# A change to a kernel

A Trainium2 kernel in Tile for eight cores. Each change is traced through the code before it is run; then its result is given, and at the end why.

## The reference

~~~python
import numpy as np
import jax
import jax.numpy as jnp
def _softmax(x, axis=-1):
    return jax.nn.softmax(x, axis=axis)
def _gelu(x):
    return jax.nn.gelu(x, approximate=True)
def _silu(x):
    return jax.nn.silu(x)
def _sigmoid(x):
    return jax.nn.sigmoid(x)
def _layernorm(x, axis=-1, eps=1e-05):
    m = jnp.mean(x, axis=axis, keepdims=True)
    v = jnp.var(x, axis=axis, keepdims=True)
    return (x - m) / jnp.sqrt(v + eps)
def _scatter_add(tgt, idx, src, axis=0):
    return tgt.at[idx].add(src)
def _segment_sum(src, seg, n):
    return jax.ops.segment_sum(src, seg, n)
kernel_name = 'mk_sandwich_d1_jaxref_r4_a9b903'
def setup_float32(seed: int=0):
    np.random.seed(seed)
    _w = jnp.asarray
    def _L0_attn_setup():
        import jax, jax.numpy as jnp
        import numpy as np
        N_HEADS = 16
        WINDOW = 64
        GLOBAL_IDX = np.array([0])
        def _global_local_mask(seq_len):
            i = jnp.arange(seq_len)[:, None]
            j = jnp.arange(seq_len)[None, :]
            g = jnp.asarray(GLOBAL_IDX)
            row_global = jnp.isin(jnp.arange(seq_len), g)
            allowed = (jnp.abs(i - j) <= WINDOW) | row_global[:, None] | row_global[None, :]
            return allowed
        key = jax.random.key(0)
        ks = jax.random.split(key, 9)
        B, S, D = (1, 512, 256)
        w = 0.02
        return {'x': jax.random.normal(ks[0], (B, S, D), jnp.float32), 'Wq': jax.random.normal(ks[1], (D, D), jnp.float32) * w, 'bq': jnp.zeros((D,), jnp.float32), 'Wk': jax.random.normal(ks[2], (D, D), jnp.float32) * w, 'bk': jnp.zeros((D,), jnp.float32), 'Wv': jax.random.normal(ks[3], (D, D), jnp.float32) * w, 'bv': jnp.zeros((D,), jnp.float32), 'Wo': jax.random.normal(ks[4], (D, D), jnp.float32) * w, 'bo': jnp.zeros((D,), jnp.float32)}
    _L0_attn_in = _L0_attn_setup()
    def _L0_ffn_setup():
        import jax, jax.numpy as jnp
        import numpy as np
        B, N, D = (4, 512, 256)
        SPARSITY = 0.01
        key = jax.random.key(0)
        k1, k2, k3 = jax.random.split(key, 3)
        x = jax.random.normal(k1, (B, N, D), dtype=jnp.float32)
        spatial = jax.random.normal(k2, (D, D), dtype=jnp.float32) * 0.02
        freq = jnp.fft.fft(spatial, axis=-1)
        k = int(D * SPARSITY)
        mag = jnp.abs(freq)
        kth = jax.lax.top_k(mag, k)[0][:, -1:]
        w_sparse = jnp.where(mag >= kth, freq, 0.0 + 0j)
        bias = jax.random.normal(k3, (D,), dtype=jnp.float32) * 0.01
        return {'x': x, 'w_freq_real': jnp.real(w_sparse).astype(jnp.float32), 'w_freq_imag': jnp.imag(w_sparse).astype(jnp.float32), 'bias': bias}
    _L0_ffn_in = _L0_ffn_setup()
    _d = {'L0_attn_x': _L0_attn_in['x'], 'L0_attn_Wq': _L0_attn_in['Wq'], 'L0_attn_bq': _L0_attn_in['bq'], 'L0_attn_Wk': _L0_attn_in['Wk'], 'L0_attn_bk': _L0_attn_in['bk'], 'L0_attn_Wv': _L0_attn_in['Wv'], 'L0_attn_bv': _L0_attn_in['bv'], 'L0_attn_Wo': _L0_attn_in['Wo'], 'L0_attn_bo': _L0_attn_in['bo'], 'L0_ffn_w_freq_real': _L0_ffn_in['w_freq_real'], 'L0_ffn_w_freq_imag': _L0_ffn_in['w_freq_imag'], 'L0_ffn_bias': _L0_ffn_in['bias']}
    _x0 = _d['L0_attn_x']
    _d['L0_attn_x'] = jax.random.normal(jax.random.fold_in(jax.random.key(0), 1), (1, 4096, 256), dtype=_x0.dtype)
    del _x0
    return _d
def reference_float32(L0_attn_x, L0_attn_Wq, L0_attn_bq, L0_attn_Wk, L0_attn_bk, L0_attn_Wv, L0_attn_bv, L0_attn_Wo, L0_attn_bo, L0_ffn_w_freq_real, L0_ffn_w_freq_imag, L0_ffn_bias):
    def _L0_attn_ref(x, Wq, bq, Wk, bk, Wv, bv, Wo, bo):
        import jax, jax.numpy as jnp
        import numpy as np
        N_HEADS = 16
        WINDOW = 64
        GLOBAL_IDX = np.array([0])
        def _global_local_mask(seq_len):
            i = jnp.arange(seq_len)[:, None]
            j = jnp.arange(seq_len)[None, :]
            g = jnp.asarray(GLOBAL_IDX)
            row_global = jnp.isin(jnp.arange(seq_len), g)
            allowed = (jnp.abs(i - j) <= WINDOW) | row_global[:, None] | row_global[None, :]
            return allowed
        B, S, D = x.shape
        H = N_HEADS
        Dh = D // H
        scale = Dh ** (-0.5)
        q = (x @ Wq + bq).reshape(B, S, H, Dh)
        k = (x @ Wk + bk).reshape(B, S, H, Dh)
        v = (x @ Wv + bv).reshape(B, S, H, Dh)
        scores = jnp.einsum('bqhd,bkhd->bhqk', q, k) * scale
        allowed = _global_local_mask(S)
        scores = jnp.where(allowed[None, None], scores, -jnp.inf)
        attn = jax.nn.softmax(scores, axis=-1)
        out = jnp.einsum('bhqk,bkhd->bqhd', attn, v).reshape(B, S, D)
        return out @ Wo + bo
    def _L0_ffn_ref(x, w_freq_real, w_freq_imag, bias):
        import jax, jax.numpy as jnp
        import numpy as np
        B, N, D = (4, 512, 256)
        SPARSITY = 0.01
        w = jax.lax.complex(w_freq_real, w_freq_imag)
        x_freq = jnp.fft.fft(x, axis=-1)
        y_freq = jnp.einsum('bnd,do->bno', x_freq, w)
        y = jnp.real(jnp.fft.ifft(y_freq, axis=-1))
        return y + bias
    x = L0_attn_x
    x = x + _layernorm(_L0_attn_ref(_layernorm(x, axis=-1), L0_attn_Wq, L0_attn_bq, L0_attn_Wk, L0_attn_bk, L0_attn_Wv, L0_attn_bv, L0_attn_Wo, L0_attn_bo), axis=-1)
    x = x + _layernorm(_L0_ffn_ref(_layernorm(x, axis=-1), L0_ffn_w_freq_real, L0_ffn_w_freq_imag, L0_ffn_bias), axis=-1)
    return x
_drawn_inputs = setup_float32
def setup_float32(seed=0):
    import zlib
    import numpy as np
    out = dict(_drawn_inputs(seed))
    spreads = {'L0_attn_bq': (0.0, 0.8),
     'L0_attn_bk': (0.0, 0.8),
     'L0_attn_bv': (0.0, 0.1),
     'L0_attn_bo': (0.0, 0.1)}
    factors = {'L0_attn_Wq': 7.05, 'L0_attn_Wk': 6.71, 'L0_ffn_bias': 7.063}
    for name, (base, spread) in spreads.items():
        noise = np.random.default_rng([zlib.crc32(name.encode()), seed]).standard_normal(out[name].shape)
        drawn = base * np.exp(spread * noise) if base else spread * noise
        out[name] = jnp.asarray(drawn.astype(out[name].dtype))
    for name, factor in factors.items():
        out[name] = (out[name] * factor).astype(out[name].dtype)
    return out
def setup_inputs():
    return {k: jnp.asarray(v).astype(jnp.bfloat16) for k, v in setup_float32(0).items()}
def reference(**inputs):
    out = reference_float32(**{k: v.astype(jnp.float32) for k, v in inputs.items()})
    return jax.tree.map(lambda v: v.astype(jnp.bfloat16), out)
~~~

## The kernel

This version passes the check below. Parts that the changes do not touch are left out, as marked.

~~~python
import numpy as np
import ml_dtypes
import concourse.bass as bass
import concourse.tile as tile
from concourse import mybir
from concourse.libnrt import PhysicalAddress
from concourse.replica_groups import get_dma_mask_from_physical, logical_to_physical_core_id
F32 = mybir.dt.float32
BF = mybir.dt.bfloat16
I32 = mybir.dt.int32
OP = mybir.AluOpType
AF = mybir.ActivationFunctionType
AX = mybir.AxisListType
ENG = mybir.EngineType
D = 256
H = 16
EPS = 1e-5
SCALE = 0.25
VSCALE = 2.0**-20
REC_LIMIT = 1e36
def input_shard_spec():
    return {}
def _bf(a):
    return np.ascontiguousarray(a.astype(ml_dtypes.bfloat16))
def _consts():
    p = np.arange(128)
    kk = (p % 64)[:, None]
    f = np.arange(64)[None, :]
    mask_l = (f >= kk).astype(np.float32)
    mask_r = (f <= kk).astype(np.float32)
    ident = np.eye(128, dtype=np.float32)
    hm = np.zeros((128, 2, 16), np.float32)
    for c in range(2):
        hm[p, c, c * 8 + p // 16] = 1.0
    sel = np.zeros((128, 16), np.float32)
    sel[p, p % 16] = 1.0
    dmask = np.zeros((128, 256), np.float32)
    for h in range(16):
        dmask[h, 16 * h : 16 * h + 16] = 1.0
    ob = np.zeros((128, 32), np.float32)
    ob[0:64, 0:16] = 1.0
    ob[64:128, 16:32] = 1.0
    e0 = np.zeros((128, 512), np.float32)
    e0[0, :] = 1.0
    cb = np.concatenate(
        [ident, mask_l, mask_r, hm.reshape(128, 32), sel, dmask, ob, e0], axis=1
    )
    evn = ((p % 32) < 16).astype(np.float32)[:, None]
    cf = np.concatenate([evn, 1.0 - evn], axis=1)
    tab = np.ones((8, 128, 12), np.float32)
    tab[0, :, 0] = 0.0
    tab[0, 0, 1] = 0.0
# ... lines 53 to 64 left out
    dft = dft.reshape(4, 2, 128, 256).transpose(0, 2, 1, 3)
    eye16 = np.zeros((128, 16), np.float32)
    eye16[p % 16 == p, :] = np.eye(16, dtype=np.float32)
    cf = np.concatenate([np.repeat(cf[None], 8, 0), tab, np.repeat(eye16[None], 8, 0)], axis=2)
    cf = np.ascontiguousarray(cf, np.float32).view(ml_dtypes.bfloat16)
    cb = np.repeat(_bf(cb)[None], 8, 0)
    cb = np.ascontiguousarray(np.concatenate([cf, cb], axis=2))
    r, c = np.arange(128)[:, None], np.arange(256)[None, :]
    band = (c - r >= 0) & (c - r <= 128)
    sm = np.stack([band & (c > 64), band, band & (c < 192)], axis=1)
    return cb, cf.shape[2], _bf(dft), _bf(np.where(sm, 0.0, -1e30))
class _Rec:
    def __init__(self, real, ready):
        self.real = real
        self.ops = []
        self.merge = True
        self.ready = ready
        self.boost = 0.0
        self.live = False
        self.rel = 0.0
    def engine(self, name):
        rec = self
        class _E:
            def __getattr__(self, meth):
                def call(*a, **k):
                    if rec.live:
                        return getattr(rec.real[name], meth)(*a, **k)
                    rec.add(name, meth, a, k)
                return call
        return _E()
    def brk(self):
        self.merge = False
    @staticmethod
    def region(ap):
        sz = mybir.dt.size(ap.dtype) // 2 if hasattr(mybir.dt, "size") else (2 if ap.dtype == F32 else 1)
        (ps, pn), rest = ap.ap[0], ap.ap[1:]
        p0 = ap.offset // ps
        off = ap.offset % ps if ps else ap.offset
        idx = np.array([off], np.int64)
        for st, n in rest:
            if st == 0 or n == 1:
                continue
            idx = (idx[:, None] + (np.arange(n) * st)[None, :]).ravel()
        if sz == 2:
            idx = np.concatenate([idx * 2, idx * 2 + 1])
        if "PSUM" in str(ap.space):
            idx = np.unique(idx // 1024)
        return ap.tensor.name, p0 // 16, (p0 + pn + 15) // 16, idx
    @staticmethod
    def is_ap(v):
        return hasattr(v, "start_partition") and hasattr(v, "ap")
    def cost(self, eng, meth, out, a, k):
        n = int(np.prod(out.shape[1:]))
        psum = "PSUM" in str(out.space) or any(self.is_ap(v) and "PSUM" in str(v.space) for v in a)
        if eng == "PE":
            if out.shape[0] <= 64 and n > 16:
                return n * 0.19 + 2
            return n * 0.5 + 20
# ... lines 123 to 150 left out
    def add(self, eng, meth, a, k):
        aps = [v for v in a if self.is_ap(v)]
        outs = []
        if "out" in k:
            outs.append(k["out"])
            ins_ = aps
        else:
            outs.append(aps[0])
            ins_ = aps[1:]
        if "accum_out" in k:
            outs.append(k["accum_out"])
        ins_ = ins_ + [v for n, v in k.items() if n not in ("out", "accum_out") and self.is_ap(v)]
        real = self.real[eng]
        dur = self.cost(eng, meth, outs[0], a, k)
        cols = 0.0
        if eng == "PE":
            mv = k["rhs"] if "rhs" in k else ins_[-1]
            cols = int(np.prod(mv.shape[1:])) * mv.shape[0] / 128.0
        self.put(eng, lambda: getattr(real, meth)(*a, **k), ins_, outs, dur, cols=cols)
    def put(self, eng, fn, reads, writes, dur, lat=None, cols=0.0):
        rd = [self.region(v) for v in reads]
        wr = [self.region(v) for v in writes]
        last = self.ops[-1] if self.ops else None
        if eng == "PE" and self.merge and last is not None and last["eng"] == "PE" and last["wr"][0][0] == wr[0][0] and last["tag"] == wr[0][0]:
            last["fns"].append(fn)
            last["rd"] += rd
            last["wr"] += wr
            last["dur"] += dur
            last["cols"] += cols
        else:
            self.ops.append(dict(eng=eng, fns=[fn], rd=rd, wr=wr, dur=dur + (40 if eng == "PE" else 0), lat=lat, tag=wr[0][0] if wr else None, boost=self.boost, cols=cols, rel=self.rel))
        self.merge = True
    def deps(self):
        wmap, readers = {}, {}
        W = 16384
        for i, o in enumerate(self.ops):
            d = set()
            for nm, a, b, idx in o["rd"]:
                m = wmap.get(nm)
                if m is not None:
                    d.update(np.unique(m[a:b][:, idx]).tolist())
            for nm, a, b, idx in o["rd"]:
# ... lines 193 to 210 left out
            o["dep"] = d
            o["r0"] = max([o["rel"]] + [self.ready.get(nm, 0.0) for nm, *_ in o["rd"]])
    def schedule(self):
        self.deps()
        ops = self.ops
        n = len(ops)
        succ = [[] for _ in range(n)]
        for i, o in enumerate(ops):
            for j in o["dep"]:
                succ[j].append(i)
        HOP = {"PE": 200.0, "ACT": 150.0, "DVE": 140.0, "Pool": 150.0}
        def hop(i, j):
            if ops[i]["lat"] is not None:
                return ops[i]["lat"]
            if ops[i]["eng"] == "PE" and ops[j]["eng"] == "PE":
                return 0.0
            return HOP[ops[i]["eng"]]
        cp = [0.0] * n
        for i in range(n - 1, -1, -1):
            cp[i] = ops[i]["dur"] + max([0.0] + [hop(i, j) + cp[j] for j in succ[i]])
        prio = [cp[i] + ops[i]["boost"] for i in range(n)]
        left = [len(o["dep"]) for o in ops]
        rdy = [o["r0"] for o in ops]
        free = {e: 6400.0 if e == "Pool" else 0.0 for e in HOP}
        avail = {e: [] for e in HOP}
        for i in range(n):
            if left[i] == 0:
                avail[ops[i]["eng"]].append(i)
        order = []
        while len(order) < n:
            best = None
            for e, lst in avail.items():
                if not lst:
                    continue
                t = max(free[e], min(rdy[i] for i in lst))
                if best is None or t < best[0]:
                    best = (t, e)
            t, e = best
            i = max((i for i in avail[e] if rdy[i] <= t + 1e-6), key=lambda i: (prio[i], -i))
            avail[e].remove(i)
            free[e] = t + ops[i]["dur"]
            ops[i]["t"] = t
            order.append(i)
            for j in succ[i]:
                rdy[j] = max(rdy[j], free[e] + hop(i, j))
                left[j] -= 1
                if left[j] == 0:
                    avail[ops[j]["eng"]].append(j)
        self.span = max(free.values())
        return order
    def issue(self):
        for i in self.schedule():
            for f in self.ops[i]["fns"]:
                f()
def kernel(tc, ins, outs):
    nc = tc.nc
    SR, GR = nc.scalar, nc.gpsimd
    out = outs[0].rearrange("o s d -> (o s) d")
    x = ins["L0_attn_x"].rearrange("o s d -> (o s) d")
    cb_np, ncf, dft_np, sm_np = _consts()
    cb_d = nc.inline_tensor(cb_np, name="k_cb")
# ... lines 272 to 276 left out
    ):
        bigs = [pm.tile([128, 2, 512], F32, name=f"big{i}") for i in range(2)]
        ms = {n: pm.tile([128, 512], F32, name="m_" + n) for n in ("uv", "po", "py", "pt")}
# ... lines 280 to 282 left out
        def big(name):
            nbig[0] += 1
            return bigs[nbig[0] % 2][:]
        def ps(name, tag, shape, dt=F32):
            v = ms[tag][:] if tag in ("uv", "po", "py", "pt") else ms[tag]
            if dt == BF:
                v = v.bitcast(BF)
            f = int(np.prod(shape[1:]))
            v = v[0 : shape[0], 0:f]
            if len(shape) == 3:
                v = v.rearrange("p (a b) -> p a b", a=shape[1])
            elif len(shape) == 4:
                v = v.rearrange("p (a b c) -> p a b c", a=shape[1], b=shape[2])
            return v
        ntile = [0]
        live_tiles = {}
        def wkt(shape, dt, name):
            if rec_.live:
                if name not in live_tiles:
                    live_tiles[name] = sb.tile(list(shape), dt, name="live_" + name)
                return live_tiles[name]
            ntile[0] += 1
            return sb.tile(list(shape), dt, name=f"{name}_{ntile[0]}")
        pid = nc.sync.partition_id()
        xmA = sb.tile([128, 2, 256], BF, name="xmA")
        xmB = sb.tile([128, 2, 256], BF, name="xmB")
        xm = [xmB[:, 0, :], xmB[:, 1, :], xmA[:, 0, :], xmA[:, 1, :]]
        xh = sb.tile([128, 256], BF, name="xh")
        x0 = sb.tile([1, 256], BF, name="x0")
        cbt = sb.tile([128, cb_np.shape[2]], BF, name="cb")
        cft = cbt[:, 0:ncf].bitcast(F32)
        cf = cft[:, 0:2]
        tab = cft[:, 2:24]
        eye16 = cft[0:16, 24:40]
        cb = cbt[:, ncf:]
        dft = sb.tile([128, 2, 2, 256], BF, name="dft")
        dfn = sb.tile([128, 2, 256], BF, name="dfn")
        cen = sb.tile([128, 2, 256], BF, name="cen")
        w4 = {n: sb.tile([128, 2, 256], BF, name=n) for n in ("Wq", "Wk", "Wv", "Wo", "wr", "wi")}
        rows = sb.tile([128, 4, 256], BF, name="rows")
        BO = sb.tile([128, 256], BF, name="BO")
        BI = sb.tile([128, 256], BF, name="BI")
        BIB = sb.tile([128, 256], BF, name="BIB")
        PG = sb.tile([128, 512], BF, name="PG")
        V0B = sb.tile([128, 256], BF, name="V0B")
        VB = sb.tile([128, 10, 8, 32], BF, name="VB")
        R0 = sb.tile([16, 8, 130], F32, name="R0")
        def wload(eng, n, key):
            eng.dma_start(w4[n][:], ins[key].rearrange("(c p) n -> p c n", p=128))
        KB = 1000.0
# ... lines 333 to 336 left out
        V, S, G, T = (rec_.engine(e) for e in ("DVE", "ACT", "Pool", "PE"))
        ready[V0B[:].tensor.name] = 6500.0
        xv = lambda st, n: x[bass.ds(st, n), :]
        zt = sb.tile([128, 256], BF, name="zt")
        nc.vector.memset(zt[:].bitcast(F32), 0.0)
        nc.vector.memset(rows[:].bitcast(F32), 0.0)
        wload(SR, "Wk", "L0_attn_Wk")
# ... lines 344 to 354 left out
        GR.dma_start(x0[:], x[0:1, :])
        for i, n in enumerate(("attn_bq", "attn_bv", "attn_bo", "ffn_bias")):
            GR.dma_start(rows[0:1, i, :], ins["L0_" + n].rearrange("(o n) -> o n", o=1))
        GR.dma_start(dfn[:], dft_d[2])
# ... lines 359 to 362 left out
        for t_ in (BO, BI):
            G.memset(t_[:].bitcast(F32), 0.0)
        ident = cb[:, 0:128]
        mask_l = cb[:, 128:192]
        mask_r = cb[:, 192:256]
        hm = cb[:, 256:288].rearrange("p (c h) -> p c h", c=2)
        sel = cb[:, 288:304]
        dmask = cb[:, 304:560]
        ob = cb[:, 560:592]
        e0 = cb[:, 592:1104]
        eps = sb.tile([128, 1], F32, name="eps")
        V.memset(eps[:], EPS)
        xn = sb.tile([128, 5, 256], BF, name="xn")
        xn0 = sb.tile([1, 256], BF, name="xn0")
        xnT = sb.tile([128, 2, 642], BF, name="xnT")
        QE = sb.tile([128, 2, 512], BF, name="QE")
        QO = sb.tile([128, 2, 512], BF, name="QO")
        KP = sb.tile([128, 2, 640], BF, name="KP")
        VP = sb.tile([128, 10, 128], BF, name="VP")
        OB = sb.tile([128, 10, 32], BF, name="OB")
        Q0B = sb.tile([128, 2, 16], BF, name="Q0B")
        K0B = sb.tile([128, 2, 16], BF, name="K0B")
        PT = sb.tile([128, 8, 1536], BF, name="PT")
        woc = sb.tile([128, 2, 256], BF, name="woc")
        Mw = sb.tile([128, 2, 256], BF, name="Mw")
        part = sb.tile([16, 130], F32, name="part")
        recv = sb.tile([128, 4, 8, 256], BF, name="recv")
        res = [sb.tile([128, 256], BF, name=f"res{t}") for t in range(4)]
        A0 = sb.tile([128, 2], F32, name="A0")
        fl = sb.tile([1, 8], F32, name="fl")
        FL = sb.tile([1, 8, 8], F32, name="FL")
        bad = sb.tile([1, 1], I32, name="bad")
        V.memset(fl[:], 0.0)
        srcs = {t: (xm[t], xn[:, t, :], 128) for t in range(4)}
        srcs[4] = (xh[:], xn[:, 4, :], 128)
        srcs[5] = (x0[:], xn0[:], 1)
        def warm(n, cols, rel):
            for i in range(n):
                rec_.brk()
                rec_.rel = rel + i * (cols * 0.8 + 5.0)
                T.matmul(ps("warm", "uv", (128, cols)), lhsT=zt[:, 0:128], rhs=zt[:, 0:cols], start=True, stop=True, skip_group_check=True)
            rec_.rel = 0.0
            rec_.brk()
        def ln0(group, name):
            for t in group:
                src, dst, pp = srcs[t]
                st = wkt([128, 6], F32, "st")
                mv = wkt([128, 2], F32, "lmv")
                lg = wkt([128, 1], F32, "llg")
                rr = wkt([128, 1], F32, "lrr")
                V.bn_stats(st[0:pp, :], src)
                V.bn_aggr(mv[0:pp, :], st[0:pp, :])
                S.activation(lg[0:pp, :], mv[0:pp, 1:2], AF.Ln, bias=eps[0:pp, :])
                S.activation(rr[0:pp, :], lg[0:pp, :], AF.Exp, scale=-0.5)
                V.tensor_scalar(dst, src, mv[0:pp, 0:1], rr[0:pp, :], op0=OP.subtract, op1=OP.mult)
        def stage(t):
            halo = t == 3
            src = [t] + ([4] if halo else [])
            pT = [ps("pT", "pt", (128, 2, 128), BF), ps("pT", "py", (128, 2, 128), BF)]
            for i, s in enumerate(src):
                for c in range(2):
                    T.transpose(pT[i][:, c, :], xn[:, s, 128 * c : 128 * c + 128], ident)
            c0 = 64 + 128 * t
            V.tensor_copy(xnT[:, :, c0 : c0 + 128], pT[0])
# ... lines 427 to 430 left out
            pk = ps("pk", "po", (128, 2, kn))
            pq = ps("pq", "uv", (128, 2, 128))
            for c in range(2):
                cs = slice(128 * c, 128 * c + 128)
                for kt in range(2):
                    T.matmul(pq[:, c, :], lhsT=w4["Wq"][:, kt, cs], rhs=xnT[:, kt, c0 : c0 + 128], start=kt == 0, stop=False)
                T.matmul(pq[:, c, :], lhsT=rows[:, 0, cs], rhs=e0[:, 0:128], start=False, stop=True)
            for c in range(2):
                cs = slice(128 * c, 128 * c + 128)
                for kt in range(2):
                    T.matmul(pk[:, c, :], lhsT=w4["Wk"][:, kt, cs], rhs=xnT[:, kt, k0 : k0 + kn], start=kt == 0, stop=kt == 1)
            q0 = 128 * t
            qc = wkt([128, 2, 128], BF, "qc")
            S.copy(qc[:], pq)
            V.tensor_scalar(QE[:, :, q0 : q0 + 128], qc[:], cf[:, 0:1], None, op0=OP.mult)
            V.tensor_scalar(QO[:, :, q0 : q0 + 128], qc[:], cf[:, 1:2], None, op0=OP.mult)
            if t in (3, 1):
                S.copy(KP[:, :, k0 : k0 + kn], pk)
            else:
                V.tensor_copy(KP[:, :, k0 : k0 + kn], pk)
        def trans0():
            px = ps("px", "py", (128, 2, 2), BF)
            for c in range(2):
                T.transpose(px[:, c, 0:1], xn0[:, 128 * c : 128 * c + 128], cb[0:1, 0:1])
            V.tensor_copy(xnT[:, :, 640], px[:, :, 0])
        wv = w4["Wv"][:].rearrange("p c (g e d) -> p c g e d", e=2, d=16)
        def vproj(b0, name):
            p4 = ps("pv4", "py", (128, 512))
            p1 = ps("pv1", "pt", (128, 128))
            for j in range(5):
# ... lines 461 to 465 left out
                for kt in range(2):
                    for e in range(2):
                        T.matmul(
# ... lines 469 to 472 left out
                            stop=kt == 1,
                            skip_group_check=True,
                        )
            if b0 == 5:
# ... lines 477 to 485 left out
        def token0():
            qk0 = ps("qk0", "pt", (128, 2, 2))
            for c in range(2):
                cs = slice(128 * c, 128 * c + 128)
                for j, wn in enumerate(("Wq", "Wk")):
                    for kt in range(2):
                        T.matmul(qk0[:, c, j : j + 1], lhsT=w4[wn][:, kt, cs], rhs=xnT[:, kt, 640:641], start=kt == 0, stop=(kt == 1 and j == 1))
                    if j == 0:
                        T.matmul(qk0[:, c, 0:1], lhsT=rows[:, 0, cs], rhs=e0[:, 0:1], start=False, stop=True)
            qk0s = sb.tile([128, 2, 2], BF, name="qk0s")
            V.tensor_copy(qk0s[:], qk0[:])
            G.tensor_tensor(Q0B[:], hm, qk0s[:, :, 0:1].broadcast_to((128, 2, 16)), OP.mult)
            G.tensor_tensor(K0B[:], hm, qk0s[:, :, 1:2].broadcast_to((128, 2, 16)), OP.mult)
            x0r = sb.tile([128, 2, 16], BF, name="x0r")
            G.tensor_copy(x0r[:], xnT[:, :, 640:641].broadcast_to((128, 2, 16)))
            pv0 = ps("pv0", "pt", (16, 256))
            for kt in range(2):
                T.matmul(pv0[:], lhsT=x0r[:, kt, :], rhs=w4["Wv"][:, kt, :], start=kt == 0, stop=kt == 1)
            V.scalar_tensor_tensor(V0B[0:16, :], pv0[:], VSCALE, dmask[0:16, :], op0=OP.mult, op1=OP.mult)
            G.tensor_tensor(OB[:], ob.unsqueeze(1).broadcast_to((128, 10, 32)), tab[:, 0:10].unsqueeze(2).broadcast_to((128, 10, 32)), OP.mult)
        def pgl(q0):
            pg = ps("pg", "py", (16, 256))
            k = 0
            for c in range(2):
                for QX in (QE, QO):
                    T.matmul(pg[:], lhsT=K0B[:, c, :], rhs=QX[:, c, q0 : q0 + 256], start=k == 0, stop=k == 3)
                    k += 1
            S.activation(PG[0:16, q0 : q0 + 256], pg[:], AF.Exp, scale=SCALE)
        slot = [0, 192, 576, 960, 1344]
        units = [(4, 0), (4, 1)] + [(s, i) for s in (3, 2, 1) for i in range(4)] + [(0, 0), (0, 1)]
        NU = len(units)
        upsum = {}
        PTe = PT[:].rearrange("p (c g) f -> p g c f", c=2)
        def scores(k):
            s, i = units[k]
            u = big("u")
            upsum[k] = u
            if s in (0, 4):
                parts = [(0, 0, 0, 64), (1, 64, 0, 128)] if s == 0 else [(8, 0, 384, 128), (9, 128, 448, 64)]
                todo = [(192 * c + off, c, b, q0, n) for c in range(2) for b, off, q0, n in parts]
                gp = i
            else:
                c, gp = i // 2, i % 2
                todo = [(192 * j, c, 2 * s + j, 64 * (2 * s + j) - 128, 192) for j in range(2)]
            for off, c, b, q0, n in todo:
                for g2 in range(2):
                    g = 2 * gp + g2
                    rs = slice(32 * g, 32 * g + 32)
                    for e, QX in enumerate((QE, QO)):
                        T.matmul(
                            u[64 * e : 64 * e + 64, g2, off : off + n],
                            lhsT=KP[rs, c, 64 * b : 64 * b + 64],
                            rhs=QX[rs, c, q0 : q0 + n],
                            start=True,
                            stop=True,
                            skip_group_check=True,
                        )
        def expo(k):
            s, i = units[k]
            u = upsum[k]
            if s in (0, 4):
                dst = PTe[:, 2 * i : 2 * i + 2, :, slot[s] : slot[s] + 192]
                S.activation(dst, u[:, :, 0:384].rearrange("p g (c f) -> p g c f", c=2), AF.Exp, scale=SCALE)
            else:
                pr = 2 * i
                S.activation(PT[:, pr : pr + 2, slot[s] : slot[s] + 384], u[:, :, 0:384], AF.Exp, scale=SCALE)
        def mask(k):
            s, i = units[k]
            if s in (0, 4):
                m = mask_r if s == 0 else mask_l
                mb = m.unsqueeze(1).unsqueeze(1).broadcast_to((128, 2, 2, 64))
                a0 = PTe[:, 2 * i : 2 * i + 2, :, slot[s] : slot[s] + 64]
                a1 = PTe[:, 2 * i : 2 * i + 2, :, slot[s] + 128 : slot[s] + 192]
                V.tensor_tensor(a0, a0, mb, OP.mult)
                G.tensor_tensor(a1, a1, mb, OP.mult)
            else:
                pr = 2 * i
                pv4 = PT[:, pr : pr + 2, slot[s] : slot[s] + 384].rearrange("p g (j f) -> p g j f", j=2)
                mb = lambda m: m.unsqueeze(1).unsqueeze(1).broadcast_to((128, 2, 2, 64))
                V.tensor_tensor(pv4[:, :, :, 0:64], pv4[:, :, :, 0:64], mb(mask_l), OP.mult)
                G.tensor_tensor(pv4[:, :, :, 128:192], pv4[:, :, :, 128:192], mb(mask_r), OP.mult)
        def ptloc(b, pr, f0, n):
            s, j = b // 2, b % 2
            if s == 0:
                off = (f0 - 128) if j == 0 else 64 + (f0 - 64)
            elif s == 4:
                off = f0 if j == 0 else 128 + f0
            else:
                off = 192 * j + f0
            return PT[:, pr, slot[s] + off : slot[s] + off + n]
        uvp = {}
        def pv_tile(t):
            uv = ps("uv", "uv" if t else "uv0", (128, 2, 2, 128))
            uvp[t] = uv
            plan = [(2 * t, 128, 64, 0), (2 * t + 1, 64, 128, 0), (2 * t + 2, 0, 128, 0), (2 * t + 3, 0, 64, 64)]
            for c in range(2):
                for w in range(2):
                    lh = V0B if w == 0 else dmask
                    T.matmul(uv[:, w, c, :], lhsT=lh[:, 128 * c : 128 * c + 128], rhs=PG[:, 128 * t : 128 * t + 128], start=(c == 0 and w == 0), stop=False, skip_group_check=True)
            for c in range(2):
                rec_.brk()
                for i, (b, f0, n, o) in enumerate(plan):
                    for w in range(2):
                        for g in range(4):
                            pr = 4 * c + g
                            gs = slice(32 * g, 32 * g + 32)
                            lh = VB[:, b, pr, :] if w == 0 else OB[:, b, :]
                            T.matmul(uv[gs, w, c, o : o + n], lhsT=lh, rhs=ptloc(b, pr, f0, n), start=False, stop=(i == 3), skip_group_check=True)
        def prep():
            for c in range(2):
                st = wkt([128, 6], F32, "wst")
                mv = wkt([128, 2], F32, "wmv")
                V.bn_stats(st[:], w4["Wo"][:, c, :])
                V.bn_aggr(mv[:], st[:])
                V.tensor_scalar(woc[:, c, :], w4["Wo"][:, c, :], mv[:, 0:1], None, op0=OP.subtract)
                rec_.brk()
            bcol = ps("bcol", "po", (128, 2, 3))
            for c in range(2):
                for k in range(3):
                    T.matmul(bcol[:, c, k : k + 1], lhsT=rows[:, 1 + k, 128 * c : 128 * c + 128], rhs=e0[:, 0:1], start=True, stop=True)
            bcs = sb.tile([128, 2, 3], BF, name="bcs")
            V.tensor_copy(bcs[:], bcol)
            pbb = ps("pbb", "po", (1, 2, 256))
            for c in range(2):
                T.matmul(pbb[:, 0, :], lhsT=bcs[:, c, 0:1], rhs=woc[:, c, :], start=c == 0, stop=False)
            for c in range(2):
                T.matmul(pbb[:, 0, :], lhsT=bcs[:, c, 1:2], rhs=cen[:, c, :], start=False, stop=c == 1)
            for c in range(2):
                T.matmul(pbb[:, 1, :], lhsT=bcs[:, c, 2:3], rhs=cen[:, c, :], start=c == 0, stop=c == 1)
            S.copy(BO[0:1, :], pbb[:, 0, :])
            S.copy(BI[0:1, :], pbb[:, 1, :])
            pbi = ps("pbi", "po", (128, 256))
            T.matmul(pbi, lhsT=e0[:, 0:128], rhs=BI[:], start=True, stop=True)
            S.copy(BIB[:], pbi)
        def prep_m():
            PQ = sb.tile([128, 2, 2, 256], BF, name="PQ")
            for oc in range(2):
                os_ = slice(128 * oc, 128 * oc + 128)
                pp = bigs[oc][:, 0, :].rearrange("p (a f) -> p a f", a=2)
                for which, terms in enumerate(((("wr", dft[:, 0]), ("wi", dft[:, 1])), (("wi", dft[:, 0]), ("wr", dfn[:])))):
                    k = 0
                    for wn, fm in terms:
                        for dc in range(2):
                            T.matmul(pp[:, which, :], lhsT=w4[wn][:, dc, os_], rhs=fm[:, dc, :], start=k == 0, stop=k == 3)
                            k += 1
                    rec_.brk()
                S.activation(PQ[:, oc, :, :], pp, AF.Copy, scale=1.0 / 256.0)
            for mc in range(2):
                ms_ = slice(128 * mc, 128 * mc + 128)
                pm_ = bigs[mc][:, 1, 0:256]
                k = 0
                for w, fm in ((0, dft[:, 0]), (1, dfn[:])):
                    for oc in range(2):
                        T.matmul(pm_, lhsT=PQ[:, oc, w, ms_], rhs=fm[:, oc, :], start=k == 0, stop=k == 3)
                        k += 1
                V.tensor_copy(Mw[:, mc, :], pm_)
        def row0_partial():
# ... lines 643 to 645 left out
            mx = sb.tile([16, 1], F32, name="mx0")
            V.reduce_max(part[:, 128:129], ps0[:], axis=AX.X)
            G.tensor_scalar(mx[:], part[:, 128:129], -SCALE, 0.0, op0=OP.mult, op1=OP.add)
            P0 = sb.tile([16, 512], BF, name="P0")
# ... lines 650 to 654 left out
            P0T = sb.tile([128, 4, 16], BF, name="P0T")
# ... lines 656 to 662 left out
        def row0_combine():
            gm = sb.tile([16, 1], F32, name="gm")
            V.reduce_max(gm[:], R0[:, :, 128], axis=AX.X)
            dd = sb.tile([16, 8], F32, name="dd")
            V.tensor_scalar(dd[:], R0[:, :, 128], gm[:], None, op0=OP.subtract)
            ww = sb.tile([16, 8], F32, name="ww")
            S.activation(ww[:], dd[:], AF.Exp, scale=SCALE)
            sw = sb.tile([16, 8], F32, name="sw")
            tot = sb.tile([16, 1], F32, name="tot")
# ... lines 672 to 674 left out
            wn = sb.tile([16, 8], F32, name="wn")
            V.tensor_scalar(wn[:], ww[:], tot[:], None, op0=OP.mult)
            dg = sb.tile([16, 8, 16], BF, name="dg")
# ... lines 678 to 682 left out
            yb = sb.tile([128, 2, 16], BF, name="yb")
# ... lines 684 to 687 left out
            om = sb.tile([16, 256], BF, name="om")
# ... lines 689 to 694 left out
        dmask_one = sb.tile([128, 1], BF, name="ones1")
        V.memset(dmask_one[:], 1.0)
        def rstd(var, name, sgn, bias=None):
            lg = wkt([128, 1], F32, name + "l")
            r = wkt([128, 1], F32, name + "r")
            S.activation(lg[:], var, AF.Ln, bias=eps[:] if bias is None else bias)
            S.activation(r[:], lg[:], AF.Exp, scale=sgn)
            return r
        def bnst(src, name):
            st = wkt([128, 6], F32, name + "s")
            mv = wkt([128, 2], F32, name + "m")
            V.bn_stats(st[:], src)
            V.bn_aggr(mv[:], st[:])
            return mv
        goods = []
        def post(t):
            uv = uvp[t]
            lr = wkt([128, 2, 2, 128], F32, "lr")
            ls, rec = lr[:, 0], lr[:, 1]
            S.activation(ls, uv[:, 1, :, :], AF.Ln, scale=VSCALE)
            S.activation(rec, ls, AF.Exp, scale=-1.0)
            AT = wkt([128, 2, 128], BF, "AT")
            V.tensor_tensor(AT[:], uv[:, 0, :, :], rec, OP.mult)
            if t == 0:
                V.scalar_tensor_tensor(AT[:, :, 0], AT[:, :, 0], tab[:, 11:12], A0[:], op0=OP.mult, op1=OP.add)
            rec_.brk()
            goods.append(lr)
            tail(AT, xm[t], res[t][:], "" if t else "0")
        def tail(AT, xsrc, dst, sx):
# ... lines 724 to 737 left out
            XT = wkt([128, 2, 128], BF, "XT")
            S.copy(XT[:], pt[:, 0:2, :])
            py = ps("py", "py" + sx, (128, 256))
# ... lines 741 to 750 left out
        def flag_send():
            pf = ps("pf", "po", (1, 512))
            for i, g in enumerate(goods):
                hi = g[:].rearrange("p a b c -> p (a b c)").bitcast(BF).rearrange("p (f k) -> p f k", k=2)[:, :, 1]
                T.matmul(pf, lhsT=dmask_one[:], rhs=hi, start=i == 0, stop=i == len(goods) - 1)
                rec_.brk()
            gd = wkt([1, 512], F32, "gd")
            V.tensor_scalar(gd[:], pf, REC_LIMIT, None, op0=OP.is_le)
            V.tensor_reduce(fl[:, 0:1], gd[:], axis=AX.X, op=OP.min)
            rec_.put("Pool", lambda: cc.remote_dma_broadcast_einops(FL[:], fl[:], remote_sem=cc.sems[5], repeat="R p f -> S p R f"), [fl[:]], [FL[:]], 100.0, lat=2500.0)
        def flag_recv():
            rec_.put("Pool", lambda: cc.wait_inc(cc.sems[5], 16, acquire=[FL[:]]), [], [FL[:]], 60.0)
            fm = wkt([1, 1], F32, "fm")
            V.tensor_reduce(fm[:], FL[:, :, 0], axis=AX.X, op=OP.min)
            V.tensor_scalar(bad[:], fm[:], 0.5, None, op0=OP.is_lt)
        def slow():
            rec_.live = True
            xA = sb.tile([128, 2, 4224], BF, name="s_xA")
            kA = sb.tile([128, 2, 4224], BF, name="s_kA")
            vA = sb.tile([128, 33, 256], BF, name="s_vA")
            sm = sb.tile([128, 3, 256], BF, name="s_sm")
# ... lines 772 to 797 left out
            for i in range(32):
# ... lines 799 to 814 left out
                U = ps("U", "py", (128, 256))
                for g in range(4):
# ... lines 817 to 829 left out
                    P = wkt([128, 4, 256], BF, f"s_P{g % 2}")
# ... lines 831 to 837 left out
                    PX = wkt([128, 8, 128], BF, "s_PX")
# ... lines 839 to 844 left out
                S.activation(ef[:], ef[:], AF.Exp, scale=SCALE)
                V.tensor_scalar(ev[:], ef[:], 1.0 / VSCALE, None, op0=OP.mult)
                V.tensor_tensor(su[:], su[:], ef[:], OP.add)
                V.reciprocal(su[:], su[:])
                eT = ps("eT", "pt", (16, 128), BF)
                T.transpose(eT, ev[:], ident)
                eS = wkt([16, 128], BF, "s_eT")
                V.tensor_copy(eS[:], eT)
                Ug = ps("Ug", "uv", (128, 256))
                T.matmul(Ug, lhsT=eS[:], rhs=V0B[0:16, :], start=True, stop=True)
                Us = wkt([128, 256], F32, "s_U")
                S.copy(Us[:], U)
                V.tensor_tensor(Us[:], Us[:], Ug, OP.add)
                Ub = wkt([128, 256], BF, "s_Ub")
                V.tensor_tensor(Ub[:].rearrange("p (h d) -> p h d", d=16), Us[:].rearrange("p (h d) -> p h d", d=16), su[:].unsqueeze(2).broadcast_to((128, 16, 16)), OP.mult)
                aT = ps("aT", "pt", (128, 2, 128), BF)
                for c in range(2):
                    T.transpose(aT[:, c, :], Ub[:, 128 * c : 128 * c + 128], ident)
                AT = wkt([128, 2, 128], BF, "s_AT")
                V.tensor_copy(AT[:], aT)
                if i == 0:
                    V.scalar_tensor_tensor(AT[:, :, 0], AT[:, :, 0], tab[:, 11:12], A0[:], op0=OP.mult, op1=OP.add)
                xt = wkt([128, 256], BF, "s_xt")
                nc.gpsimd.dma_start(xt[:], x[128 * i : 128 * i + 128, :])
# ... lines 869 to 871 left out
        def phys(arm, r):
            base = arm.logical - arm.logical % 8
            return PhysicalAddress.from_phys(logical_to_physical_core_id(base + r, arm.node_id_4), node_id=arm.node_id_4)
        def mask_of(a, b):
            return get_dma_mask_from_physical(a.phys, b.phys)
        ov = out.rearrange("(c t p) d -> t p c d", c=8, t=4)
        def gather(ts):
            def go():
                for arm in tc.SwitchCoreId([ENG.Pool, ENG.SP], n=128):
                    me = arm.logical % 8
                    dst = phys(arm, 0)
                    if me == 0:
                        n = sum(bin(mask_of(phys(arm, r), dst)).count("1") for r in range(1, 8))
                        for t in ts:
                            cc.wait_inc(cc.sems[t], n, acquire=[recv[:, t]])
                        for t in ts:
                            nc.sync.dma_start(ov[t][:, 0:1], res[t][:].unsqueeze(1))
                            nc.sync.dma_start(ov[t][:, 1:8], recv[:, t, 1:8])
                    else:
                        for t in ts:
                            cc.remote_dma(recv[:, t, me, :], res[t][:], remote_sem=cc.sems[t], pid=dst.pnc, routing_id=dst.rid, dma_engine_mask=mask_of(arm.pa, dst))
            rec_.put("Pool", go, [res[t][:] for t in ts], [recv[:, t] for t in ts], 700.0)
        groups = [list(range(8))]
        with (
            tc.collective(replica_groups=groups, shared_outs=[R0[:], recv[:], FL[:]], sems=6) as cc,
            tc.manual_schedule(engines={ENG.PE, ENG.DVE, ENG.Activation, ENG.Pool}),
        ):
            def unit(k):
                scores(k)
                expo(k)
                mask(k)
            warm(18, 256, 800.0)
            warm(6, 256, 5300.0)
            prep_m()
            ln0((3, 4), "lA")
            stage(3)
            ln0((2, 5), "lB")
            unit(0)
            unit(1)
            stage(2)
# ... lines 912 to 920 left out
            for k in range(6, 10):
                unit(k)
            row0_partial()
            vproj(0, "B")
            pgl(0)
            rec_.put("Pool", lambda: cc.remote_dma_broadcast_einops(R0[:], part[:], remote_sem=cc.sems[4], repeat="R p f -> S p R f"), [part[:]], [R0[:]], 100.0, lat=2500.0)
            prep()
            pv_tile(3)
            post(3)
            for k in range(10, 14):
                unit(k)
            pv_tile(2)
            post(2)
            unit(14)
            unit(15)
            rec_.put("Pool", lambda: cc.wait_inc(cc.sems[4], 16, acquire=[R0[:]]), [], [R0[:]], 60.0)
            row0_combine()
            gather((3,))
            gather((2,))
            pv_tile(1)
            post(1)
            warm(6, 256, 36000.0)
            pv_tile(0)
            post(0)
            flag_send()
            flag_recv()
            gather((1,))
            gather((0,))
            rec_.issue()
        fv = nc.values_load(bad[0:1, 0:1], engines=[ENG.PE, ENG.DVE, ENG.Activation, ENG.Pool])
        with tc.If(fv != 0):
            slow()
~~~

## The check

Each version is built for the chip and then run in the instruction-level simulator with its race detector on. The run must end, and the outputs must be finite and agree with the reference within bounds. A version can fail by a data race, a semaphore race, a deadlock, NaN or inf, wrong values, a read of memory that it has not written, or a refusal by the build. The simulator fills memory that was never written with NaN and refuses most reads of bytes that still belong to an earlier tile. Tile gives a tile its slot at its first write; tiles of one tag take their slots in the order in which the code first writes them, while other ready work may be reordered; a deadlock over slots is found when the kernel is built.

## Change 1, to the kernel above

~~~diff
--- before.py
+++ after.py
@@ -26,14 +26,15 @@
     p = np.arange(128)
     kk = (p % 64)[:, None]
     f = np.arange(64)[None, :]
-    mask_l = (f >= kk).astype(np.float32)
-    mask_r = (f <= kk).astype(np.float32)
+    mask_l = np.where(f >= kk, 0.0, -30000.0).astype(np.float32)
+    mask_r = np.where(f <= kk, 0.0, -30000.0).astype(np.float32)
     ident = np.eye(128, dtype=np.float32)
     hm = np.zeros((128, 2, 16), np.float32)
     for c in range(2):
         hm[p, c, c * 8 + p // 16] = 1.0
     sel = np.zeros((128, 16), np.float32)
-    sel[p, p % 16] = 1.0
+    sel[:, 0] = (p % 32) < 16
+    sel[:, 1] = (p % 32) >= 16
     dmask = np.zeros((128, 256), np.float32)
     for h in range(16):
         dmask[h, 16 * h : 16 * h + 16] = 1.0
@@ -166,6 +167,8 @@
         if eng == "PE":
             mv = k["rhs"] if "rhs" in k else ins_[-1]
             cols = int(np.prod(mv.shape[1:])) * mv.shape[0] / 128.0
+            if outs[0].shape[0] in (32, 64):
+                cols *= outs[0].shape[0] / 128.0
         self.put(eng, lambda: getattr(real, meth)(*a, **k), ins_, outs, dur, cols=cols)
     def put(self, eng, fn, reads, writes, dur, lat=None, cols=0.0):
         rd = [self.region(v) for v in reads]
@@ -396,11 +399,11 @@
         srcs = {t: (xm[t], xn[:, t, :], 128) for t in range(4)}
         srcs[4] = (xh[:], xn[:, 4, :], 128)
         srcs[5] = (x0[:], xn0[:], 1)
-        def warm(n, cols, rel):
+        def warm(n, cols, rel, bank="uv"):
             for i in range(n):
                 rec_.brk()
                 rec_.rel = rel + i * (cols * 0.8 + 5.0)
-                T.matmul(ps("warm", "uv", (128, cols)), lhsT=zt[:, 0:128], rhs=zt[:, 0:cols], start=True, stop=True, skip_group_check=True)
+                T.matmul(ps("warm", bank, (128, cols)), lhsT=zt[:, 0:128], rhs=zt[:, 0:cols], start=True, stop=True, skip_group_check=True)
             rec_.rel = 0.0
             rec_.brk()
         def ln0(group, name):
@@ -443,7 +446,10 @@
             qc = wkt([128, 2, 128], BF, "qc")
             S.copy(qc[:], pq)
             V.tensor_scalar(QE[:, :, q0 : q0 + 128], qc[:], cf[:, 0:1], None, op0=OP.mult)
-            V.tensor_scalar(QO[:, :, q0 : q0 + 128], qc[:], cf[:, 1:2], None, op0=OP.mult)
+            if t == 3:
+                V.tensor_scalar(QO[:, :, q0 : q0 + 128], qc[:], cf[:, 1:2], None, op0=OP.mult)
+            else:
+                G.tensor_tensor(QO[:, :, q0 : q0 + 128], qc[:], sel[:, 1:2].unsqueeze(1).broadcast_to((128, 2, 128)), OP.mult)
             if t in (3, 1):
                 S.copy(KP[:, :, k0 : k0 + kn], pk)
             else:
@@ -540,6 +546,16 @@
                             stop=True,
                             skip_group_check=True,
                         )
+            if s == 0:
+                mb = mask_r.unsqueeze(1).broadcast_to((128, 2, 64))
+            elif s == 4:
+                mb = mask_l.unsqueeze(1).broadcast_to((128, 2, 64))
+            else:
+                mb = cb[:, 128:256].rearrange("p (a f) -> p a f", a=2)
+            mb = mb.unsqueeze(1).broadcast_to((128, 2, 2, 64))
+            for g2 in range(2):
+                uo = u[:, g2, 0:384].rearrange("p (j a f) -> p j a f", j=2, a=3)[:, :, 0:3:2, :]
+                T.matmul(uo, lhsT=ident, rhs=mb, start=False, stop=True, skip_group_check=True)
         def expo(k):
             s, i = units[k]
             u = upsum[k]
@@ -549,21 +565,6 @@
             else:
                 pr = 2 * i
                 S.activation(PT[:, pr : pr + 2, slot[s] : slot[s] + 384], u[:, :, 0:384], AF.Exp, scale=SCALE)
-        def mask(k):
-            s, i = units[k]
-            if s in (0, 4):
-                m = mask_r if s == 0 else mask_l
-                mb = m.unsqueeze(1).unsqueeze(1).broadcast_to((128, 2, 2, 64))
-                a0 = PTe[:, 2 * i : 2 * i + 2, :, slot[s] : slot[s] + 64]
-                a1 = PTe[:, 2 * i : 2 * i + 2, :, slot[s] + 128 : slot[s] + 192]
-                V.tensor_tensor(a0, a0, mb, OP.mult)
-                G.tensor_tensor(a1, a1, mb, OP.mult)
-            else:
-                pr = 2 * i
-                pv4 = PT[:, pr : pr + 2, slot[s] : slot[s] + 384].rearrange("p g (j f) -> p g j f", j=2)
-                mb = lambda m: m.unsqueeze(1).unsqueeze(1).broadcast_to((128, 2, 2, 64))
-                V.tensor_tensor(pv4[:, :, :, 0:64], pv4[:, :, :, 0:64], mb(mask_l), OP.mult)
-                G.tensor_tensor(pv4[:, :, :, 128:192], pv4[:, :, :, 128:192], mb(mask_r), OP.mult)
         def ptloc(b, pr, f0, n):
             s, j = b // 2, b % 2
             if s == 0:
@@ -899,7 +900,6 @@
             def unit(k):
                 scores(k)
                 expo(k)
-                mask(k)
             warm(18, 256, 800.0)
             warm(6, 256, 5300.0)
             prep_m()
@@ -927,10 +927,12 @@
             prep()
             pv_tile(3)
             post(3)
+            warm(3, 256, 26000.0, "py")
             for k in range(10, 14):
                 unit(k)
             pv_tile(2)
             post(2)
+            warm(3, 256, 29000.0, "py")
             unit(14)
             unit(15)
             rec_.put("Pool", lambda: cc.wait_inc(cc.sems[4], 16, acquire=[R0[:]]), [], [R0[:]], 60.0)
@@ -939,7 +941,7 @@
             gather((2,))
             pv_tile(1)
             post(1)
-            warm(6, 256, 36000.0)
+            warm(8, 256, 34000.0)
             pv_tile(0)
             post(0)
             flag_send()
~~~

### Trace

1. Hunks in order.
 - `mask_l`, `mask_r`: 1/0 become 0/-30000. `sel`: from one-hot on p%16 to two parity columns, 0 and 1. `cb` keeps its widths (sel is still 16 wide).
 - `add`: `cols` is scaled for outputs of 32 or 64 partitions.
 - `warm`: new `bank` argument.
 - `stage`: for t other than 3, `QO` is written by Pool from `qc` and `sel[:, 1:2]`.
 - `scores`: two new matmuls per unit, `lhsT=ident`, `rhs=mb`, `start=False`, into the `bigs` banks.
 - `mask` and its call are removed (DVE and Pool products on `PT`).
 - Two `warm(3, 256, ..., "py")` are added; the third becomes `warm(8, 256, 34000.0)`.

2. Masks as additive terms. Does -30000 behave after the exponential? `expo` computes exp(0.25·u); with -30000 added, the argument is near -7500 and the result is 0. bf16 rounding of 30000 is harmless, and 0·-30000 in the identity product is finite. The identity gives out[p, f] = mask[p, f], with kk = p%64, so both 64-partition halves receive the same pattern as before. Values and geometry hold, provided the matmul really adds.

3. `sel`. It sits at `cb[:, 288:304]`, so `sel[:, 1:2]` is column 289, holding 1 where p%32 >= 16. That equals `cf[:, 1:2] = 1.0 - evn`. Whether the old one-hot `sel` was read in left-out lines (row0_combine is partly left out) cannot be told here, so nothing is drawn from it.

4. `QO` on Pool. `G.tensor_tensor(QO[:, :, q0 : q0 + 128], qc[:], sel...)`: all three operands are SBUF bf16. `sel[:, 1:2].unsqueeze(1)` is (128,1,1), broadcast to (128,2,128), matching `qc`. `qc` is written by `S.copy(qc[:], pq)` beforehand. No PSUM operand reaches Pool, so the instruction is legal; Tile supplies the semaphore. `QE` on DVE reads the same `qc`, which is a read beside a read.

5. Shapes of the mask matmul. `u[:, g2, 0:384]` rearranged with j=2, a=3, f=64 and sliced `0:3:2` gives (128,2,2,64): columns 0–63, 128–191, 192–255, 320–383. That is 256 columns inside one 2 KiB bank, since `bigs` is [128, 2, 512] fp32 and g2 picks the bank. For middle slots `cb[:, 128:256]` is mask_l then mask_r, falling on a=0 and a=2. For s=0 both are mask_r, for s=4 both mask_l, the same places as the removed `mask` used. Operands are in SBUF and the output is in PSUM. Legal.

6. What do the written bits hold when the mask matmul arrives? All score matmuls have `start=True`; the mask matmul has `start=False`. The Trainium skill's PSUM page says that a first matmul clears the bits of the whole 2 KiB bank on the quadrants it writes, not just its own columns, and that a later matmul without the flag adds where the bit is set and overwrites where it is clear.
 Trip by hand, unit 2: `units[2]` = (3, 0), c=0, gp=0, `todo` = (off 0, b=6, q0=256, n=192) and (off 192, b=7, q0=320, n=192). Bank g2=0:
 - off 0, e=0: partitions 0–63. Clears the bank's bits on quadrants 0, 1; sets columns 0–191.
 - off 0, e=1: partitions 64–127. Same on quadrants 2, 3.
 - off 192, e=0: `start=True` again. Clears all of the bank on quadrants 0, 1, columns 0–191 included; sets 192–383.
 - off 192, e=1: same on quadrants 2, 3.
 The data of columns 0–191 stays, but its bits are clear.
 Mask matmul: columns 192–255 and 320–383 have set bits and receive score + mask. Columns 0–63 and 128–191 have clear bits and are overwritten with the bare mask, 0 or -30000. The scores there are lost.

7. Edge slots. Unit 0 = (4, 0): `parts` = (8, off 0, q0 384, n 128), (9, off 128, q0 448, n 64); with c the offsets are 0, 128, 192, 320. The last start is at 320 with n=64, so only 320–383 keep set bits; masked columns 0–63, 128–191 and 192–255 are all overwritten. Last unit 15 = (0, 1): offsets 0, 64, 192, 256; the last start is 256–383, so 320–383 adds and the other three blocks are overwritten. Bank g2=1 follows the same sequence in every unit.

8. Could another issue order save it? `put` merges consecutive PE closures whose first written tensor has the same name: all score and mask closures of a unit write one `big`, so they form one op and run in `fns` order. PSUM writes land in issue order on TensorE. A different order of the score matmuls would not help either: whichever region starts last keeps bits, and the others lose theirs. `skip_group_check=True` on each also keeps a group check in the simulator from being an evident stop.

9. Consequence. `expo` turns an overwritten allowed element into exp(0) = 1 in place of exp(0.25·score); forbidden ones still become 0. Everything is finite. Size: Wq at 0.02·7.05 on a normalised 256-vector gives q with spread about 2.3, and k about 2.1; sixteen products give a score spread near 19, times 0.25 near 5. Replacing such logits by 0 in at least half of the masked blocks distorts the softmax strongly, and the layer norm after attention rescales the result to order one, so the error does not shrink.
 Could `slow()` recover it? It runs only if `bad` is set, when bits of `lr` exceed `REC_LIMIT`. Denominators are finite positive sums, and an exp(0) does not make them tiny. The recomputation is not triggered by this.

10. Is there a race in the mask write against the reader? `expo` on ACT reads `u` after the merged op, an ordinary dependency that Tile orders. The previous use of the same `big` (two units earlier) is ordered by the same tracking. The score matmuls of one bank use one row group, and the mask matmul uses all of them; matmuls complete in order, though the skill warns of different row tiles of one tiling mode in one bank. A full-array matmul is not such a tile pair as described, so this stays a possibility of low weight.

11. `warm` into "py". `T.matmul(ps("warm", bank, ...))` writes zeros to columns 0–255 of `m_py`, a bank also used by `pgl`, `vproj` and others. Region tracking reduces PSUM to bank granularity, so it is ordered after earlier readers and before later writers; later users such as `pgl` begin with `start=k == 0`. `rel` only delays. Harmless.

12. Removal of `mask`. `PT` is now written only by `expo`, and `pv_tile` reads it through `ptloc`; slots stay fully covered. No explicit wait went with the removed block.

13. Weighing. The cleared bits of step 6 occur on every schedule and in every unit, giving finite but wrong attention. The possibilities of steps 3 and 10 are weaker. The forecast is a run that ends with wrong values.

Verdict before the run: it gives wrong values (chance of passing: 4 in 100).

### Result

The version gave wrong values.

~~~text
AssertionError: relative error 2.735181e-01 > 2e-2
assert 0.2735181467935362 < 0.02
~~~

## Trying a fix

Step 6 found this fault. The relative error 2.735181e-01 against 2e-2 is its result: `start=True` at a later `off` clears bits that the `start=False` mask matmul needs. Clearing must happen once per bank and half, at `off` 0, which leads every `todo`; later offsets then overwrite on clear bits.

~~~diff
--- before.py
+++ after.py
@@ -543,5 +543,5 @@
                             lhsT=KP[rs, c, 64 * b : 64 * b + 64],
                             rhs=QX[rs, c, q0 : q0 + n],
-                            start=True,
+                            start=off == 0,
                             stop=True,
                             skip_group_check=True,
~~~

Each half of a bank is cleared once. The later score matmuls cover disjoint columns and overwrite there, so columns 0 to 383 all have set bits and all four mask blocks add. No space or count changes. The remaining risk is a left-out reader of `sel`, `mask_l` or `mask_r` that still expects the old values, which wrong values had hidden; no printed line shows one. A pass is expected. Chance of passing: 88 in 100.

The patched version passed the check.

The pass confirms the cause: only `start=off == 0` changed, and the wrong values went. The patch cures the fault, adds no order and gives up nothing of the change. The doubts of step 3 and the forecast about left-out readers of `sel`, `mask_l` and `mask_r` did no harm in this check, though those lines remain unseen. The patched version was not run on a chip.

## Why change 1 failed

The deciding rule is the Trainium skill's PSUM page: a start clears the written bits of the whole 2 KiB bank on the quadrants written, and a matmul without it overwrites where the bit is clear. The old kernel also started every score matmul, but nothing accumulated afterwards; `mask` multiplied `PT` after the exponential. The page measured these bits on trn2, so a chip would be harmed too; not run there.

The trace in hindsight. The forecast was right. Step 6 decided it: "The data of columns 0–191 stays, but its bits are clear." One detail in step 11 is false: it names `pgl` as a later user of "py" after the added `warm` calls, but `pgl(0)` comes before them, `pv_tile(3)` already needs the rest of `PG`, and no `pgl` call is printed after them. The later users are others, such as `tail`, and the verdict does not rest on this. Steps 7 and 8 hold too.

Step 3 left open whether left-out lines read `sel`. The patched version keeps the new `sel` and passed, so no such reader did harm that the check sees. Step 10's row-tile doubt drew no report from the simulator, and the patched version keeps the mask matmul as it was; on a chip it is not run. Step 9's size estimate, scaled scores near 5, fits an error well above the bound.

To carry over. When a change adds an accumulating matmul over a PSUM bank that several `start=True` matmuls filled in separate columns, replay the written bits start by start: each start clears the bits of earlier columns in that bank on the quadrants it writes.
